# A change to a kernel

A Trainium2 kernel in raw Bass. Each change is traced through the code before it is run; then its result is given, and at the end why.

## The inputs

From the reference program:

~~~python
kernel_name = 'mk_gnn_preln_d4_gnn_r32_5d1252'
~~~

The reference program's inputs, by name, type and shape:

~~~text
x: float32 [3125, 128]
src: int32 [103125]
dst: int32 [103125]
edge_attr_16: float32 [103125, 16]
edge_type_8: int32 [103125]
L0_gnn_W: float32 [128, 256]
L0_gnn_b: float32 [256]
L2_gnn_W_rel: float32 [8, 128, 128]
L2_gnn_W_self_w: float32 [128, 128]
L2_gnn_W_self_b: float32 [128]
L3_gnn_W_lin: float32 [128, 128]
L3_gnn_W_edge: float32 [128, 16]
L3_gnn_att_src: float32 [1, 4, 32]
L3_gnn_att_dst: float32 [1, 4, 32]
L3_gnn_att_edge: float32 [1, 4, 32]
L3_gnn_bias: float32 [128]
L3_gnn_ln_gamma: float32 [128]
L3_gnn_ln_beta: float32 [128]
~~~

## The kernel

This version passes the check below. Parts that the changes do not touch are left out, as marked.

~~~python
import concourse.bass as bass
from concourse import mybir
from contextlib import ExitStack
FP = mybir.dt.float32
BF = mybir.dt.bfloat16
F16 = mybir.dt.float16
U8 = mybir.dt.uint8
I32 = mybir.dt.int32
ALU = mybir.AluOpType
ACT = mybir.ActivationFunctionType
AX = mybir.AxisListType
PE = mybir.EngineType.PE
DVE = mybir.EngineType.DVE
P = 128
N = 3125
D = 128
E = 103125
H, C = 4, 32
ED = 16
R = 8
NB = 26
NPAD = NB * P
K = 26
IT = 31
T = K * IT
HK = K // 2
NQ = 7
RG = 4 * K
G = 8
GL = T - (G - 1) * RG
TAIL = E - (T - 1) * P
PAD_NODE = 25 * P - 1
ARENA = 6 * NPAD + 3 * K * ED + 3 * T * H
BIG = 1.0e37
EPS = 1e-5
W_ALL = 16 * 13
OF = {"gcn": 0, "rel": NB, "att": 2 * NB, "end": 3 * NB}
FULL = N // P
REST = N - FULL * P
NP = K // 2
W = 14
HI = 25
BW = HI * P
SLAB = (12 * P, 13 * P)
def mm(n):
    return n * T
class Ring:
    def __init__(self, name, sem, share):
        self.oh = sem(name + "_onehot_ready")
        self.mm = sem(name + "_tile_added")
        self.ix = sem(name + "_index_chunk_copied")
        self.share = share
        self.g = [sem(f"{name}_gathered{k}") for k in range(K // share)]
    def wait_gathered(self, eng, k, m, i):
        if k % self.share == 0:
            eng.wait_ge(self.g[k // self.share], 16 * self.share * (m * IT + i + 1))
def build(nc, x, src, dst, ea, et, w0, b0, wrel, wself, bself, wlin, wedge, attsrc, attdst, attedge,
          bias, gamma, beta, out):
    ctx = ExitStack()
    with ctx:
        def sb(name, shape, dt=FP):
            return ctx.enter_context(nc.sbuf_tensor(name, shape, dt))
        def sem(name):
            return ctx.enter_context(nc.semaphore(name))
        def dram(name, shape, dt=FP):
            return nc.dram_tensor(name, shape, dt, kind="Internal").ap()
        tab = [dram(f"tab{n}", (NPAD, D)) for n in (0, 1)]
        tab2 = dram("tab2", (NPAD * R, D))
        tab3 = dram("tab3", (NPAD, D))
        tabs = [tab[0], tab[1], tab2, tab3]
        block_lin = dram("block_lin", (T, 2), I32)
        src_lo_row = dram("src_lo_row", (T * P,), BF)
        dst_lo_row = dram("dst_lo_row", (T * P,), BF)
        ends = dram("ends", (5, H, T))
        carries = dram("carries", (2, H, T))
        X = sb("X", [P, NB, D])
        Hn = sb("Hn", [P, NB, D])
        arena = sb("arena", [P, ARENA])
        at = 0
        def carve(n):
            nonlocal at
            at += n
            assert at <= ARENA
            return arena[:, at - n:at]
        agg = carve(NPAD).rearrange("p (b d) -> p b d", d=D)
        cen = carve(NPAD).rearrange("p (b d) -> p b d", d=D)
        oh = carve(K * 256).rearrange("p (k w) -> p k w", w=256)
        xg = carve(K * D).rearrange("p (k d) -> p k d", d=D)
        xw = carve(K * D).rearrange("p (k d) -> p k d", d=D)
        ea_buf = carve(2 * K * ED).rearrange("p (s k f) -> p s k f", s=2, f=ED)
        ea_tmp = carve(K * ED).rearrange("p (k f) -> p k f", f=ED)
        EA = carve(T * H).rearrange("p (i h k) -> p i h k", h=H, k=K)
        SDZM = carve(2 * T * H)
        count = arena[:, ARENA - HI * BW // 4:ARENA].bitcast(U8).rearrange("p (b d) -> p b d", d=BW)
        parts = arena[:, NPAD:NPAD + 3 * NPAD // 2].bitcast(BF).rearrange("p (n d) -> p n d", n=3)
        left = arena[:, NPAD + 3 * NPAD // 2:3 * NPAD]
        slab_at = (0, SLAB[0] // 2)
        slabs = [left[:, slab_at[n]:slab_at[n] + SLAB[n] // 2].bitcast(BF) for n in range(2)]
        deg_row = arena[0:1, 0:BW]
        src_oh = arena[:, 2 * NPAD:2 * NPAD + K * P // 2].bitcast(BF).rearrange("p (k n) -> p k n", k=K)
        pair_at = (0, 2 * NPAD + K * P // 2)
        assert pair_at[1] + NP * HI * W // 2 + K <= ARENA - HI * BW // 4
        slo_buf = arena[:, pair_at[1] + NP * HI * W // 2:pair_at[1] + NP * HI * W // 2 + K]
        pair_oh = [arena[:, a:a + NP * HI * W // 2].bitcast(BF).rearrange("p (s n) -> p s n", s=NP) for a in pair_at]
        sq = oh.rearrange("p k w -> p (k w)")[:, 0:NPAD].rearrange("p (b d) -> p b d", d=D)
        t2_stage = xg.rearrange("p k d -> p (k d)")[:, 0:2 * R * D].rearrange("p (s n) -> p s n", s=2)
        at = 0
        SROW = IT * P
        zt = carve(SROW)
        brk = carve(SROW)
        dt_ = carve(SROW)
        fw = carve(SROW)
        bw = carve(SROW)
        ch = arena[0:H, 0:9 * T].rearrange("h (q t) -> h q t", t=T)
        at = NPAD
        rows = carve(4 * K * P // 2).bitcast(BF).rearrange("p (w s n) -> p w s n", w=2, s=2)
        ohs = carve(NQ * 2 * P).bitcast(BF).rearrange("p (s n) -> p s n", s=NQ)
        ohd = carve(NQ * 2 * P).bitcast(BF).rearrange("p (s n) -> p s n", s=NQ)
        hi_mask = carve(2 * K * NB).rearrange("p (s k b) -> p s k b", s=2, b=NB)
        prod = carve(2 * 4 * NB * H).rearrange("p (s n) -> p s n", s=2)
        sd_two = carve(2 * K * 2 * H).rearrange("p (s k w) -> p s k w", s=2, w=2 * H)
        at = NPAD * 2
        rows_i = [carve(G * P).bitcast(I32).rearrange("p (g e) -> p g e", e=P) for _ in range(3)]
        rows_f = [carve(G * P).rearrange("p (g e) -> p g e", e=P) for _ in range(5)]
        lo_i = carve(G * P).bitcast(I32).rearrange("p (g e) -> p g e", e=P)
        lo_b = [carve(G * P // 2).bitcast(BF).rearrange("p (g e) -> p g e", e=P) for _ in range(2)]
        rel = sb("rel", [P, T])
        hi = sb("hi", [P, T])
        idx = sb("idx", [P, T], I32)
        hidx = sb("hidx", [P, T], I32)
        idx_buf = sb("idx_buf", [P, K], I32)
        SD, ZM = (SDZM[:, n * T * H:(n + 1) * T * H].rearrange("p (i h k) -> p i h k", h=H, k=K) for n in range(2))
        code = sb("code", [P, T])
        slo = sb("slo", [P, T])
        base_row = sb("base_row", [1, T // 2], I32)
        base_f = arena[0:1, 2 * T:2 * T + T // 2]
# ... lines 137 to 148 left out
        part = sb("part", [P, 1])
        wide = sb("wide", [P, 256])
        wide_b = sb("wide_b", [P, 256], BF)
        ident = sb("ident", [P, P])
        ones = sb("ones", [P, P])
# ... lines 154 to 165 left out
        WR = sb("WR", [P, R, D])
        WSn = sb("WSn", [P, D])
        WS = sb("WS", [P, D])
        BS = sb("BS", [1, D])
        WLn = sb("WLn", [P, D])
        WL = sb("WL", [P, D + 2 * H])
        WE = sb("WE", [P, ED])
# ... lines 173 to 176 left out
        U = sb("U", [P, H, ED])
        vecs = sb("vecs", [P, 3, D])
        ssrc = sb("ssrc", [P, NB, H])
        sdst = sb("sdst", [P, NB + 1, H])
        den = sb("den", [P, NB, H])
# ... lines 182 to 194 left out
        ps = ctx.enter_context(nc.psum_tensor("ps", [P, 4096], FP))
        BK = 512
# ... lines 197 to 202 left out
        s_io = sem("iotas_written")
        s_v = sem("vector_steps")
        s_a = sem("scalar_steps")
        s_t = sem("index_turned")
        s_tc = sem("index_copied")
        s_scr = sem("index_scratch_written")
        s_b0 = sem("block_row_loaded")
        s_pe0 = sem("weights_turned")
        slow, main = Ring("slow", sem, HK), Ring("main", sem, 1)
        s_z = sem("psum_zeroed")
        s_acc_free = sem("psum_read")
        s_tabw = sem("table_written")
        s_tabr = sem("table_ready")
        s_ea = [sem(f"edge_attr_loaded{k}") for k in range(2)]
        s_eau = sem("edge_attr_used")
        s_xw = sem("rows_weighted")
        s_st = sem("block_staged")
        s_tp = sem("block_turned")
        s_lt = sem("turned_copied")
        s_mo = sem("block_multiplied")
        s_of = sem("block_taken")
        s_ae = sem("act_block_out")
        s_t2 = [sem(f"tab2_block_written{k}") for k in range(2)]
        s_row = [sem(f"lo_rows_loaded{k}") for k in range(2)]
        s_rowu = sem("lo_rows_used")
        s_qoh = sem("quad_onehots")
        s_qmm = sem("quad_picked")
        s_qd = sem("quad_reduced")
        s_pass_a = sem("pass_a_done")
        s_zs = sem("scores_staged")
        s_zt = sem("scores_turned")
        s_ztc = sem("scores_turned_copied")
        s_dt = sem("dst_rows_loaded")
        s_ends = sem("ends_moved")
        s_out = sem("out_written")
        s_et = sem("edge_term_steps")
        s_ae0 = sem("gelu_block")
        s_xb = sem("block_added")
        s_hm = sem("hi_mask_written")
        s_pr = sem("quad_steps")
        s_qd = sem("quad_psum_read")
        s_eb = sem("weights_staged")
        s_base = sem("pair_bases_loaded")
        s_bc = sem("pair_bases_spread")
        s_cnt0 = sem("counts_zeroed")
        s_po = sem("pair_onehots")
        s_so = sem("source_onehots")
        s_slo = sem("source_columns_copied")
        s_pm = sem("pair_multiplied")
        s_pa = sem("pair_added")
        s_sl = [sem(f"slab_ready{n}") for n in range(2)]
        s_su = [sem(f"slab_used{n}") for n in range(2)]
        s_tot = sem("degrees_turned")
        s_flag = sem("flag_written")
        s_sv = sem("vector_steps_slow")
        s_dense = sem("dense_sums_done")
        s_split = [sem(f"table_split{n}") for n in range(2)]
        s_tabs = sem("slow_table_ready")
        s_prod = sem("quad_masked")
        s_sdc = sem("two_blocks_read")
        s_rq = sem("reduced")
        s_ect = sem("ends_turned")
        s_held = sem("pool_waits_over")
        zmf = ZM[:, :, :, :].rearrange("p i h k -> p (i h k)")
        eaf = EA[:, :, :, :].rearrange("p i h k -> p (i h k)")
        ready = {m: sem("ready_" + m) for m in (
            "pads_set index_rows index_cols att weights c0 c0_var h0 ln0_sq ln0_std deg sqrt_deg table0 agg0 "
            "c1 c1_var ln1_sq ln1_std table1 c2 c2_var ln2_sq ln2_std h2 c3 c3_var ln3_sq ln3_std h3 table3 "
            "dst_pads ends_cols ends carries carries_read alpha exp c4 c4_var ln4_sq ln4_std elu_min elu_exp "
            "score_tables weights3 bases counted deg_row parts0 parts1 final").split()}
        block = ctx.enter_context(nc.Block())
        class Steps:
            def __init__(self, eng, s):
                self.eng, self.sem, self.n = eng, s, 0
            def __call__(self, ins):
                ins.then_inc(self.sem, 1)
                self.n += 1
                self.eng.wait_ge(self.sem, self.n)
        def take_flag(eng):
            eng.wait_ge(s_flag, 1)
            return eng.value_load(flag[0:1, 0:1], min_val=0, max_val=1)
        @block.sync
        def _(sp):
# ... lines 286 to 316 left out
            for g in range(G):
                n = RG if g < G - 1 else GL
                sp.dma_start(block_lin[g * RG:g * RG + n, :], b0_lin[0:n, g, :]).then_inc(s_scr, 16)
            for row, b in ((src_lo_row, lo_b[0]), (dst_lo_row, lo_b[1])):
# ... lines 321 to 328 left out
            def write_table(n, mark):
                sp.wait_ge(ready[mark], 1)
                sp.dma_start(tabs[n].rearrange("(b p) d -> p b d", p=P), agg[:, :, :]).then_inc(s_tabr, 16)
            def slow_table(n, mark):
                sp.wait_ge(ready[mark], 1)
                sp.dma_start(tabs[n].rearrange("(b p) d -> p b d", p=P), agg[:, :, :]).then_inc(s_tabs, 16)
# ... lines 335 to 338 left out
            t2 = tab2.rearrange("(b p r) d -> b p (r d)", p=P, r=R)
            with sp.Fori(0, NB // 2) as i:
                for s in range(2):
                    sp.wait_ge(s_of, OF["rel"] + 2 * i + s + 3)
                    sp.dma_start(t2[bass.ds(2 * i + s, 1), :, :].rearrange("o p n -> (o p) n"), t2_stage[:, s, :]).then_inc(s_t2[s], 16)
            def edge_chunk(i, s, tiles):
                sp.dma_start(ea_buf[:, s, 0:tiles, :],
                             ea[bass.ds(i * (K * P), tiles * P), :].rearrange("(k p) f -> p k f", p=P)
                             ).then_inc(s_ea[s], 16)
            with sp.Fori(0, IT // 2) as j:
                for s in range(2):
                    sp.wait_ge(s_eau, 2 * j + s + 1)
                    edge_chunk(2 * j + s, s, K)
            sp.wait_ge(s_eau, IT)
            edge_chunk(IT - 1, 0, K - 1)
            sp.dma_start(ea_buf[0:TAIL, 0, K - 1, :], ea[(T - 1) * P:E, :]).then_inc(s_ea[0], 16)
            write_table(3, "table3")
            def lo_rows(i, s):
                for w, row in enumerate((src_lo_row, dst_lo_row)):
                    sp.dma_start(rows[:, w, s, :], row[bass.ds(i * (K * P), K * P)]
                                 .rearrange("(o n) -> o n", o=1).broadcast_to([P, K * P])).then_inc(s_row[s], 16)
            sp.wait_ge(ready["table3"], 1)
            with sp.Fori(0, IT // 2) as j:
                for s in range(2):
                    sp.wait_ge(s_rowu, 2 * j + s + 1)
                    lo_rows(2 * j + s, s)
# ... lines 365 to 392 left out
        def _(pool):
# ... lines 394 to 397 left out
            pool.memset(zero_w[:, :], 0.0).then_inc(s_io, 1)
            pool.iota(io_c[:, :], [[1, HI * W]], base=0, channel_multiplier=0).then_inc(s_io, 1)
            pool.memset(ones_b[:, :], 1.0).then_inc(s_io, 1)
            pool.wait_ge(ready["index_cols"], 1)
            pool.wait_ge(s_scr, 16 * (G + 4))
            pool.memset(count.rearrange("p b d -> p (b d)").bitcast(I32), 0).then_inc(s_cnt0, 1)
            pool.wait_ge(ready["h0"], 1)
            pool.sem_inc(s_so, 1)
            with pool.Fori(0, IT) as i:
                pool.wait_ge(s_so, NP * i + 1)
                pool.tensor_copy(slo_buf[:, :], slo[:, bass.ds(i * K, K)]).then_inc(s_slo, 1)
                pool.wait_ge(s_slo, i + 1)
                pool.sem_inc(s_held, 1)
                for p in range(NP):
                    pool.wait_ge(s_pm, NP * i + p + 1)
                    pool.sem_inc(s_held, 1)
                    for k in (2 * p, 2 * p + 1):
                        last = pool.tensor_scalar(src_oh[:, k, :], wide_b[:, 0:P], slo_buf[:, k:k + 1], None, ALU.is_equal)
                    last.then_inc(s_so, 1)
            def gather(r, n, m, table, indices):
                with pool.Fori(0, IT) as i:
                    for half in range(2):
                        pool.wait_ge(r.mm, mm(n) + i * K + HK * (half + 1))
                        pool.sem_inc(s_held, 1)
                        pool.tensor_copy(idx_buf[:, half * HK:(half + 1) * HK],
                                         indices[:, bass.ds(i * K + half * HK, HK)]).then_inc(r.ix, 1)
                        pool.wait_ge(r.ix, 2 * IT * m + 2 * i + half + 1)
                        pool.sem_inc(s_held, 1)
                        for k in range(half * HK, (half + 1) * HK):
                            pool.indirect_dma_start(
                                out=xg[:, k, :], out_offset=None, in_=table,
                                in_offset=bass.IndirectOffsetOnAxis(ap=idx_buf[:, k:k + 1], axis=0)
                            ).then_inc(r.g[k // r.share], 16)
            fits = take_flag(pool)
            with pool.If(fits == 0):
                for n in range(2):
                    pool.wait_ge(s_tabs, 16 * (n + 1))
                    gather(slow, n + 1, n, tabs[n], idx)
            for t in s_t2:
                pool.wait_ge(t, 16 * (NB // 2))
            gather(main, 0, 0, tab2, hidx)
            pool.wait_ge(s_tabr, 16)
            pool.wait_ge(ready["alpha"], 1)
            gather(main, 1, 1, tab3, idx)
        @block.scalar
        def _(act):
            step = Steps(act, s_a)
            def mark(name):
                act.sem_inc(ready[name], 1)
            def std(v_mark, name):
                act.wait_ge(ready[v_mark], 1)
                step(act.activation(sq, cen, ACT.Square))
                mark(name + "_sq")
                act.wait_ge(ready[v_mark + "_var"], 1)
                step(act.activation(st[:, 3, :], st[:, 2, :], ACT.Sqrt))
                mark(name + "_std")
            def turn_blocks(n, source, mark_v, mm_used):
                act.wait_ge(ready[mark_v], 1)
                def pair(i, first=False):
# ... lines 457 to 466 left out
                    if n == 1:
                        for s in range(2):
                            act.wait_ge(s_mo, NB + 2 * i + s + 1)
                            if not first:
                                act.wait_ge(s_t2[s], 16 * i)
                            act.activation(t2_stage[:, s, 512:1024],
                                           ps[:, (3 * s + 1) * BK:(3 * s + 2) * BK], ACT.Copy).then_inc(s_ae, 1)
                pair(0, True)
                with act.Fori(1, NB // 2) as i:
                    pair(i)
            act.sem_inc(s_ztc, 2)
            def cast_slabs(n):
                with act.Fori(0, HI) as b:
                    act.wait_ge(s_su[0], n * HI + b + 1)
                    act.activation(slabs[0], count[:, bass.ds(b, 1), 0:SLAB[0]].rearrange("p o d -> p (o d)"),
                                   ACT.Copy).then_inc(s_sl[0], 1)
# ... lines 483 to 501 left out
            def out_z(i, s):
                act.wait_ge(s_zt, i + 1)
                act.activation(zt[0:RG, bass.ds(i * P, P)], ps[0:RG, s * BK:s * BK + P], ACT.Copy).then_inc(s_ztc, 1)
            def out_m(i, s):
                act.wait_ge(s_zt, IT + i + 1)
                act.activation(ZM[:, bass.ds(i, 1), :, :].rearrange("p o h k -> p (o h k)"),
                               ps[:, s * BK:s * BK + RG], ACT.Copy).then_inc(s_ztc, 1)
# ... lines 509 to 532 left out
        def _(dve):
            step = Steps(dve, s_v)
            def mark(name):
                dve.sem_inc(ready[name], 1)
            def tt(o, a, b, op):
                step(dve.tensor_tensor(o, a, b, op))
            def ts(o, a, s1, s2, op0, op1=None):
                if op1 is None:
                    step(dve.tensor_scalar(o, a, s1, None, op0))
                else:
                    step(dve.tensor_scalar(o, a, s1, s2, op0, op1))
            def split3(parts, a, left):
                for n in range(3):
                    source = a if n == 0 else left
                    step(dve.tensor_copy(parts[:, n, :], source))
                    if n < 2:
                        tt(left, source, parts[:, n, :], ALU.subtract)
            def across(ap, n=D):
                return ap.unsqueeze(2).broadcast_to([ap.shape[0], ap.shape[1], n])
            def layernorm(name, mark_c):
                source = X if name != "ln4" else agg
                step(dve.tensor_reduce(st[:, 0, :], source[:, :, :], AX.X, ALU.add))
                ts(st[:, 1, :], st[:, 0, :], 1.0 / D, None, ALU.mult)
                tt(cen, source[:, :, :], across(st[:, 1, :]), ALU.subtract)
                mark(mark_c)
                dve.wait_ge(ready[name + "_sq"], 1)
                step(dve.tensor_reduce(st[:, 0, :], sq, AX.X, ALU.add))
                ts(st[:, 2, :], st[:, 0, :], 1.0 / D, EPS, ALU.mult, ALU.add)
                mark(mark_c + "_var")
                dve.wait_ge(ready[name + "_std"], 1)
                step(dve.reciprocal(st[:, 5, :], st[:, 3, :]))
                tt(cen, cen, across(st[:, 5, :]), ALU.mult)
            dve.sem_inc(s_of, 2)
            dve.sem_inc(s_qd, 7)
            dve.sem_inc(s_pa, NP)
            dve.sem_inc(s_eau, 2)
            dve.sem_inc(s_rowu, 2)
            for n in range(3):
                step(dve.memset(rows_i[n][:, :, :], 0 if n == 2 else PAD_NODE))
            step(dve.memset(X[:, :, :], 0.0))
            step(dve.memset(b0_row[:, :, :, :], 0))
            mark("pads_set")
            step(dve.memset(head[:, :], 0.0))
            for h in range(H):
                step(dve.memset(head[h * C:(h + 1) * C, h:h + 1], 1.0))
# ... lines 578 to 580 left out
            step(dve.tensor_copy(part[:, :], io_p[:, :]))
            step(dve.tensor_copy(wide[:, :], io_w[:, :]))
            step(dve.tensor_copy(wide_b[:, :], io_w[:, :]))
            ts(ident[:, :], wide[:, 0:P], part[:, 0:1], None, ALU.is_equal)
            dve.wait_ge(s_rows, 16 * 9)
            di, si, ti = (r[0:RG, :, :] for r in rows_i)
# ... lines 587 to 605 left out
            mark("index_rows")
            for n, o in enumerate((rel, idx, hidx, hi, code)):
                for g in range(G):
                    m = RG if g < G - 1 else GL
# ... lines 610 to 622 left out
            tt(inside[:, :], inside[:, :], in_tmp, ALU.mult)
            step(dve.scalar_tensor_tensor(code[:, :], hi[:, :], float(W), code[:, :], ALU.mult, ALU.add))
            step(dve.scalar_tensor_tensor(code[:, :], code[:, :], 1.0, inside[:, :], ALU.add, ALU.mult))
            ts(code[:, :], code[:, :], 1.0, None, ALU.subtract)
# ... lines 627 to 644 left out
            def onehots(r, n, i, k):
                if k % HK == 0:
                    dve.wait_ge(r.mm, mm(n) + i * K + k + HK)
                dve.tensor_scalar(oh[:, k, :], wide[:, :], rel[:, bass.ds(i * K + k, 1)], None,
                                  ALU.is_equal).then_inc(r.oh, 1)
            def load_bases(i, p):
                n = min(4, NP - p)
                return nc.values_load_multi_w_load_instructions(
                    base_row[0:1, bass.ds(i * NP + p, n)],
                    engines=(DVE,), min_val=0, max_val=N - 1,
                    skip_runtime_bounds_check_because="destinations are nodes")[1]
            def pair_onehots(i, p):
                dve.wait_ge(s_pm, NP * i + p + 1)
                for k in (2 * p, 2 * p + 1):
                    last = dve.tensor_scalar(pair_oh[k % 2][:, p, :], wide_c[:, :], code[:, bass.ds(i * K + k, 1)], None,
                                             ALU.is_equal)
                last.then_inc(s_po, 1)
            def add_pair(i, p, regs):
                dve.wait_ge(s_pm, NP * i + p + 1 + NP)
                dve.wait_ge(s_pa, NP * i + p + NP)
                window = count[:, :, bass.ds(regs[p % 4], W)]
                dve.tensor_tensor(window, window, ps[:, (p % 8) * BK:(p % 8) * BK + HI * W].rearrange("p (b w) -> p b w", w=W),
                                  ALU.add).then_inc(s_pa, 1)
            dve.wait_ge(s_cnt0, 1)
            with dve.Fori(0, IT) as i:
                for p in range(NP + 2):
                    if p < NP:
                        pair_onehots(i, p)
                    if p >= 2:
                        if (p - 2) % 4 == 0:
                            regs = load_bases(i, p - 2)
                        add_pair(i, p - 2, regs)
            dve.wait_ge(s_pa, NP + T // 2)
            mark("counted")
            def cast_slabs(n, done):
                with dve.Fori(0, HI) as b:
                    dve.wait_ge(s_su[1], n * HI + b + 1)
                    dve.tensor_copy(slabs[1], count[:, bass.ds(b, 1), SLAB[0]:BW].rearrange("p o d -> p (o d)")
                                    ).then_inc(s_sl[1], 1)
                dve.wait_ge(s_dense, done)
            cast_slabs(0, 1)
            step(dve.tensor_copy(deg_row, ps[0:1, 0:BW]))
            mark("deg_row")
            step(dve.tensor_reduce(total[:, :], deg_row, AX.X, ALU.add))
            step(dve.tensor_scalar(flag[:, :], total[:, :], float(E), None, ALU.is_equal))
            dve.wait_ge(s_tot, 1)
            step(dve.tensor_copy(deg[:, :], small[:, 0:NB]))
            dve.sem_inc(s_flag, 1)
            fits = take_flag(dve)
            with dve.If(fits == 0):
                with dve.Fori(0, IT) as i:
                    for k in range(K):
                        onehots(slow, 0, i, k)
# ... lines 698 to 733 left out
            def edge_term(i, s):
                for h in range(H):
                    c = 2 * h
                    dve.tensor_tensor(ea_tmp, ea_buf[:, s, :, :],
                                      U[:, h, :].unsqueeze(1).broadcast_to([P, K, ED]), ALU.mult).then_inc(s_et, 1)
                    dve.wait_ge(s_et, 8 * i + c + 1)
                    dve.tensor_reduce(EA[:, bass.ds(i, 1), h, :].rearrange("p o k -> p (o k)"), ea_tmp, AX.X, ALU.add).then_inc(s_et, 1)
                    dve.wait_ge(s_et, 8 * i + c + 2)
                dve.sem_inc(s_eau, 1)
            def take_sums(factor):
                tt(agg, acc[:, 0:NPAD].rearrange("p (b d) -> p b d", d=D), across(factor), ALU.mult)
# ... lines 745 to 763 left out
            def take_relations(i, first=False):
                for s in range(2):
                    dve.wait_ge(s_mo, NB + 2 * i + s + 1)
                    if not first:
                        dve.wait_ge(s_t2[s], 16 * i)
                    dve.tensor_copy(cen[:, bass.ds(2 * i + s, 1), :].rearrange("p o d -> p (o d)"),
                                    ps[:, (3 * s + 2) * BK:(3 * s + 2) * BK + D]).then_inc(s_xb, 1)
                    dve.tensor_copy(t2_stage[:, s, 0:512], ps[:, 3 * s * BK:(3 * s + 1) * BK]).then_inc(s_xb, 1)
                    dve.wait_ge(s_xb, NB + 4 * i + 2 * s + 2)
                    dve.wait_ge(s_ae, 2 * i + s + 1)
                    dve.sem_inc(s_of, 1)
            take_relations(0, True)
            with dve.Fori(1, NB // 2) as i:
                take_relations(i)
            with dve.Fori(0, IT // 2) as j:
                for s in range(2):
                    for k in range(K):
# ... lines 781 to 794 left out
            mark("h3")
            with dve.Fori(0, NB // 2) as i:
                for s in range(2):
                    b = bass.ds(2 * i + s, 1)
# ... lines 799 to 801 left out
                    dve.tensor_copy(sdst[:, b, :].rearrange("p o d -> p (o d)"), o[:, D:D + H]).then_inc(s_xb, 1)
                    dve.tensor_copy(ssrc[:, b, :].rearrange("p o d -> p (o d)"), o[:, D + H:D + 2 * H]).then_inc(s_xb, 1)
                    dve.wait_ge(s_xb, 3 * NB + 6 * i + 3 * s + 3)
                    dve.sem_inc(s_of, 1)
            dve.wait_ge(s_of, OF["end"] + 2)
            mark("table3")
            split3(ssrc3, ssrc[:, :, :].rearrange("p b h -> p (b h)"), split_tmp[:, 0:NB * H])
            split3(sdst3, sdst[:, :, :].rearrange("p b h -> p (b h)"), split_tmp[:, :])
            mark("score_tables")
            def build(i, q, s):
                n = 4 if q < NQ - 1 else 2
                cols = slice(q * 4 * P, q * 4 * P + n * P)
                for o, w in ((ohs, 0), (ohd, 1)):
                    ins = dve.tensor_scalar(o[:, q, 0:n * P], rows[:, w, s, cols], part[:, 0:1], None, ALU.is_equal)
                ins.then_inc(s_qoh, 1)
            def pick(i, q, s):
                n = 4 if q < NQ - 1 else 2
                dve.wait_ge(s_qmm, NQ * i + q + 1)
                bank = ps[:, q * BK:(q + 1) * BK]
                pr = prod[:, q % 2, 0:n * NB * H].rearrange("p (k b h) -> p k b h", b=NB, h=H)
                dve.tensor_tensor(pr, bank[:, 0:n * NB * H].rearrange("p (k b h) -> p k b h", b=NB, h=H),
                                  hi_mask[:, s, 4 * q:4 * q + n, :].unsqueeze(3).broadcast_to([P, n, NB, H]),
                                  ALU.mult).then_inc(s_prod, 1)
                dve.tensor_copy(sd_two[:, s, 4 * q:4 * q + n, :],
                                bank[:, 4 * NB * H:4 * NB * H + n * 2 * H].rearrange("p (k w) -> p k w", w=2 * H)).then_inc(s_qd, 1)
                dve.wait_ge(s_prod, NQ * i + q + 1)
                dve.tensor_reduce(ZM[:, bass.ds(i, 1), :, 4 * q:4 * q + n].rearrange("p o h k -> p (o k) h"),
                                  pr.rearrange("p k b h -> p k h b"), AX.X, ALU.add).then_inc(s_rq, 1)
            def pass_a_step(i, s, j, more=True):
                dve.tensor_tensor(hi_mask[:, s, :, :],
                                  hi[:, bass.ds(i * K, K)].unsqueeze(2).broadcast_to([P, K, NB]),
                                  wide[:, 0:NB].unsqueeze(1).broadcast_to([P, K, NB]), ALU.is_equal).then_inc(s_hm, 1)
                dve.tensor_scalar(in_block[:, s, 0, :], rel[:, bass.ds(i * K, K)], float(P), None, ALU.is_lt).then_inc(s_hm, 1)
                dve.tensor_scalar(in_block[:, s, 1, :], rel[:, bass.ds(i * K, K)], float(P), None, ALU.is_ge).then_inc(s_hm, 1)
                if more:
                    dve.wait_ge(s_row[1 - s], 32 * (j + s) + 32)
                dve.wait_ge(s_hm, 3 * i + 3)
                for q in range(NQ):
                    pick(i, q, s)
                    if more:
                        build(i + 1, q, 1 - s)
                dve.wait_ge(s_qd, NQ * (i + 2))
                two = sd_two[:, s, :, :].rearrange("p k (w h) -> p w h k", w=2)
                for w in range(2):
                    dve.tensor_tensor(two[:, w], two[:, w],
                                      in_block[:, s, w, :].unsqueeze(1).broadcast_to([P, H, K]), ALU.mult).then_inc(s_pr, 1)
                if more:
                    dve.wait_ge(s_qoh, NQ * (i + 2))
                    dve.sem_inc(s_rowu, 1)
                dve.wait_ge(s_pr, 3 * i + 2)
                dve.tensor_tensor(SD[:, bass.ds(i, 1), :, :].rearrange("p o h k -> p (o h) k"),
                                  two[:, 0], two[:, 1], ALU.add).then_inc(s_pr, 1)
            dve.wait_ge(s_row[0], 32)
            for q in range(NQ):
                build(0, q, 0)
            dve.wait_ge(s_qoh, NQ)
            dve.sem_inc(s_rowu, 1)
            with dve.Fori(0, IT // 2) as j:
                for s in range(2):
                    pass_a_step(2 * j + s, s, j)
            pass_a_step(IT - 1, 0, IT // 2, more=False)
            dve.wait_ge(s_pr, 3 * IT)
            dve.wait_ge(s_rq, 7 * IT)
            dve.wait_ge(s_tabr, 16)
            tt(EA[:, :, :, :], EA[:, :, :, :], ZM[:, :, :, :], ALU.add)
            step(dve.memset(dt_.bitcast(I32)[0:RG, (IT - 1) * P:IT * P], PAD_NODE))
            mark("dst_pads")
            def from_scores(i, s):
                return dve.tensor_copy(stage[:, s, 0:RG], EA[:, bass.ds(i, 1), :, :].rearrange("p o h k -> p (o h k)"))
            def from_maxima(i, s):
                return dve.tensor_copy(stage[0:RG, s, :], bw[0:RG, bass.ds(i * P, P)])
            def stage_all(copy, base):
                for s in range(2):
                    copy(s, s).then_inc(s_zs, 1)
                with dve.Fori(1, IT // 2) as j:
                    for s in range(2):
                        dve.wait_ge(s_zt, base + 2 * j + s - 1)
                        copy(2 * j + s, s).then_inc(s_zs, 1)
                dve.wait_ge(s_zt, base + IT - 2)
                copy(IT - 1, 0).then_inc(s_zs, 1)
# ... lines 882 to 897 left out
            step(dve.tensor_tensor_scan(bw[0:RG, ::-1], brk[0:RG, ::-1], zt[0:RG, ::-1], -BIG, ALU.add, ALU.max))
            step(dve.tensor_copy(ends_sb[:, 0, :].unsqueeze(2), f3[:, :, P - 1:P]))
            step(dve.tensor_copy(ends_sb[:, 1, :].unsqueeze(2), w3[:, :, 0:1]))
            tt(ends_sb[:, 2, :].unsqueeze(2), d3[:, :, 0:1], d3[:, :, P - 1:P], ALU.is_equal)
            step(dve.tensor_copy(ends_sb[:, 3, :].unsqueeze(2), d3[:, :, 0:1]))
            step(dve.tensor_copy(ends_sb[:, 4, :].unsqueeze(2), d3[:, :, P - 1:P]))
            mark("ends_cols")
            dve.wait_ge(s_ect, 1)
# ... lines 906 to 964 left out
            def over_blocks(n):
                return vecs[:, n, :].unsqueeze(1).broadcast_to([P, NB, D])
# ... lines 967 to 979 left out
        def _(pe):
# ... lines 981 to 1004 left out
            def load_blocks(i, k):
                return nc.values_load_multi_w_load_instructions(
                    b0_row[0:1, bass.ds(i, 1), k:k + 4, :].rearrange("p o k w -> p (o k w)"),
                    engines=(PE,), min_val=0, max_val=NB - 2,
                    skip_runtime_bounds_check_because="blocks are below NB - 1")[1]
            def zero_psum():
                for b in range(8):
                    last = pe.matmul(ps[:, b * BK:(b + 1) * BK], zero_w[:, :], zeros[:, :], start=True, stop=True)
            def add_block(k, b, w, kind):
                one = oh[:, k, w * P:(w + 1) * P]
                if kind == "count":
                    return pe.matmul(small[:, bass.ds(b + w, 1)], one, ones[:, 0:1],
                                     start=False, stop=False, skip_group_check=True)
                last = pe.matmul(acc[:, bass.ds(b * P + w * P, P)], one, (xw if kind == "weighted" else xg)[:, k, :],
                                 start=False, stop=False, skip_group_check=True)
                if kind == "weighted":
                    last = pe.matmul(small[:, bass.ds(b * (3 * H) + w * (3 * H), 3 * H)],
                                     oh_b[:, k, w * P:(w + 1) * P], e3_buf[:, k // HK, k % HK, :],
                                     start=False, stop=False, skip_group_check=True)
                return last
# ... lines 1025 to 1044 left out
            def with_counts(n, product):
                zero_psum()
                with pe.Fori(0, HI) as b:
                    row = nc.tensor.snap(b * P)
                    for h in range(2):
                        pe.wait_ge(s_sl[h], n * HI + b + 1)
                        last = product(h, row)
                        last.then_inc(s_su[h], 1)
            def degrees(h, row):
                for c in range(0, SLAB[h], BK):
                    n = min(BK, SLAB[h] - c)
                    o = h * SLAB[0] + c
                    last = pe.matmul(ps[0:1, o:o + n], ones_b[:, :], slabs[h][:, c:c + n], start=False, stop=False,
                                     skip_group_check=True)
                return last
            def sums(h, row):
                for c in range(0, SLAB[h], P):
                    o = h * SLAB[0] + c
                    for m in range(3):
                        last = pe.matmul(acc[:, o:o + P], slabs[h][:, c:c + P], parts[:, m, bass.ds(row, P)],
                                         start=False, stop=False, skip_group_check=True)
                return last
            def sum_neighbours(n):
                with pe.If(fits > 0):
                    pe.wait_ge(ready[f"parts{n}"], 1)
                    with_counts(n + 1, sums)
                    pe.drain().then_inc(s_dense, 1)
                with pe.If(fits == 0):
                    add_tiles(slow, n + 1, n, "rows")
            def multiply_blocks(n, bank_of, product):
                with pe.Fori(0, NB // 2) as i:
                    for s in range(2):
                        pe.wait_ge(s_st, NB * n + 2 * i + s + 1)
                        pe.transpose(turned[s], stage[:, s, :], ident[:, :]).then_inc(s_tp, 1)
                    for s in range(2):
                        pe.wait_ge(s_lt, NB * n + 2 * i + s + 1)
                        pe.wait_ge(s_of, NB * n + 2 * i + s + 1)
                        product(s, bank_of * s * BK).then_inc(s_mo, 1)
            def gcn(s, o):
                pe.matmul(ps[:, o:o + 2 * D], ones[0:1, :], B0[:, :], start=True, stop=False)
                return pe.matmul(ps[:, o:o + 2 * D], lt[:, s, :], W0[:, :], start=False, stop=True)
            def relations(s, o):
                for c in range(2):
                    pe.matmul(ps[:, o + c * BK:o + (c + 1) * BK], lt[:, s, :],
                              WR[:, 4 * c:4 * c + 4, :].rearrange("p r d -> p (r d)"), start=True, stop=True)
                pe.matmul(ps[:, o + 2 * BK:o + 2 * BK + D], ones[0:1, :], BS[:, :], start=True, stop=False)
                return pe.matmul(ps[:, o + 2 * BK:o + 2 * BK + D], lt[:, s, :], WS[:, :], start=False, stop=True)
            def attention(s, o):
                return pe.matmul(ps[:, o:o + D + 2 * H], lt[:, s, :], WL[:, :], start=True, stop=True)
            with pe.Fori(0, IT) as i:
                for p in range(NP):
                    pe.wait_ge(s_so, NP * i + p + 2)
                    pe.wait_ge(s_po, NP * i + p + 1)
                    free = NP * i + p + 1 + (8 if p < NP - 8 else 0 if p < 8 else NP - 8)
                    pe.wait_ge(s_pa, free)
                    for k in range(2):
                        last = pe.matmul(ps[:, (p % 8) * BK:(p % 8) * BK + HI * W], src_oh[:, 2 * p + k, :],
                                         pair_oh[k][:, p, :], start=(k == 0), stop=(k == 1))
                    last.then_inc(s_pm, 1)
            pe.wait_ge(ready["counted"], 1)
            with_counts(0, degrees)
# ... lines 1106 to 1126 left out
            pe.wait_ge(s_of, OF["end"] + 2)
            with pe.Fori(0, IT) as i:
                for q in range(NQ):
                    n = 4 if q < NQ - 1 else 2
                    regs = load_blocks(i, 4 * q)
                    pe.wait_ge(s_qoh, NQ * i + q + 1)
                    pe.wait_ge(s_qd, NQ * i + q + 1)
                    for kk in range(n):
                        o = q * BK + kk * NB * H
                        for part3 in range(3):
                            pe.matmul(ps[:, o:o + NB * H], ohs[:, q, kk * P:(kk + 1) * P], ssrc3[:, part3, :],
                                      start=(part3 == 0), stop=(part3 == 2))
                        o = q * BK + 4 * NB * H + kk * 2 * H
                        b = nc.tensor.snap(regs[2 * kk] * H)
                        for part3 in range(3):
                            last = pe.matmul(ps[:, o:o + 2 * H], ohd[:, q, kk * P:(kk + 1) * P],
                                             sdst3[:, part3, bass.ds(b, 2 * H)], start=(part3 == 0), stop=(part3 == 2))
                    last.then_inc(s_qmm, 1)
            def turn(base, cols):
                def one(i, s):
                    pe.wait_ge(s_zs, base + i + 1)
                    pe.wait_ge(s_ztc, base + i + 1)
                    if cols:
                        pe.transpose(ps[0:RG, s * BK:s * BK + P], stage[:, s, 0:RG], ident[:, :]).then_inc(s_zt, 1)
                    else:
                        pe.transpose(ps[:, s * BK:s * BK + RG], stage[0:RG, s, :], ident[0:RG, 0:RG]).then_inc(s_zt, 1)
                with pe.Fori(0, IT // 2) as j:
                    for s in range(2):
                        one(2 * j + s, s)
                one(IT - 1, 0)
            pe.wait_ge(s_qd, NQ + NQ * IT)
            turn(0, True)
            pe.wait_ge(ready["ends_cols"], 1)
# ... lines 1160 to 1169 left out
_INS = ['x', 'src', 'dst', 'edge_attr_16', 'edge_type_8', 'L0_gnn_W', 'L0_gnn_b', 'L2_gnn_W_rel', 'L2_gnn_W_self_w',
        'L2_gnn_W_self_b', 'L3_gnn_W_lin', 'L3_gnn_W_edge', 'L3_gnn_att_src', 'L3_gnn_att_dst', 'L3_gnn_att_edge',
        'L3_gnn_bias', 'L3_gnn_ln_gamma', 'L3_gnn_ln_beta']
_OUTS = [((3125, 128), 'float32')]
def kernel(**inputs):
# ... lines 1175 to 1180 left out
    for name in _INS:
        a = _np.ascontiguousarray(inputs[name])
        arrays[f"in_{name}_dram"] = a
        args.append(nc.dram_tensor(f"in_{name}_dram", a.shape, _mybir.dt.from_np(a.dtype), kind="ExternalInput").ap())
    for i, (shape, dtype) in enumerate(_OUTS):
        dt = _mybir.dt.from_np(_np.dtype(dtype))
        args.append(nc.dram_tensor(f"out_{i}_dram", shape, dt, kind="ExternalOutput").ap())
# ... lines 1188 to 1192 left out
~~~

## The check

Each version is built for the chip and then run in the instruction-level simulator with its race detector on. The run must end, and the outputs must be finite and agree with the reference within bounds. A version can fail by a data race, a semaphore race, a deadlock, NaN or inf, wrong values, a read of memory that it has not written, or a refusal by the build. The simulator fills memory that was never written with NaN and refuses most reads of bytes that still belong to an earlier tile. The race detector takes semaphore waits and drains, with what follows from them, as order. Queue order serves between TensorE's matmuls and transposes, except in the row-tile case below; on another engine it does not order a compute instruction's write after an earlier compute instruction's read, whatever the distance. It also counts as data races, when nothing orders them, two engines on one PSUM bank and 32-partition quadrant, reads included; two matmuls from different row tiles of one tiling mode into one bank and quadrant; and two Pool instructions in which different Q7 cores both read or both write the same 16 partitions, the cores being counted from each operand's start partition. A wait on an engine's compute instruction covers its earlier compute instructions. Most reads of SBUF or PSUM bytes last written under another tensor's name are refused, padding included.

## Change 1, to the kernel above

~~~diff
--- before.py
+++ after.py
@@ -25,6 +25,7 @@
 T = K * IT
 HK = K // 2
 NQ = 7
+NM = 4
 RG = 4 * K
 G = 8
 GL = T - (G - 1) * RG
@@ -41,6 +42,7 @@
 W = 14
 HI = 25
 BW = HI * P
+BY_DVE = (4, 10)
 SLAB = (12 * P, 13 * P)
 def mm(n):
     return n * T
@@ -67,6 +69,7 @@
         tab = [dram(f"tab{n}", (NPAD, D)) for n in (0, 1)]
         tab2 = dram("tab2", (NPAD * R, D))
         tab3 = dram("tab3", (NPAD, D))
+        score_tab = dram("score_tab", (NPAD, H))
         tabs = [tab[0], tab[1], tab2, tab3]
         block_lin = dram("block_lin", (T, 2), I32)
         src_lo_row = dram("src_lo_row", (T * P,), BF)
@@ -116,9 +119,10 @@
         rows = carve(4 * K * P // 2).bitcast(BF).rearrange("p (w s n) -> p w s n", w=2, s=2)
         ohs = carve(NQ * 2 * P).bitcast(BF).rearrange("p (s n) -> p s n", s=NQ)
         ohd = carve(NQ * 2 * P).bitcast(BF).rearrange("p (s n) -> p s n", s=NQ)
-        hi_mask = carve(2 * K * NB).rearrange("p (s k b) -> p s k b", s=2, b=NB)
+        hi_mask = carve(2 * 4 * NM * NB).rearrange("p (s k b) -> p s k b", s=2, b=NB)
         prod = carve(2 * 4 * NB * H).rearrange("p (s n) -> p s n", s=2)
         sd_two = carve(2 * K * 2 * H).rearrange("p (s k w) -> p s k w", s=2, w=2 * H)
+        sg = carve((NQ - NM) * 4 * H).rearrange("p (q k h) -> p q k h", k=4, h=H)
         at = NPAD * 2
         rows_i = [carve(G * P).bitcast(I32).rearrange("p (g e) -> p g e", e=P) for _ in range(3)]
         rows_f = [carve(G * P).rearrange("p (g e) -> p g e", e=P) for _ in range(5)]
@@ -209,9 +213,6 @@
         s_b0 = sem("block_row_loaded")
         s_pe0 = sem("weights_turned")
         slow, main = Ring("slow", sem, HK), Ring("main", sem, 1)
-        s_z = sem("psum_zeroed")
-        s_acc_free = sem("psum_read")
-        s_tabw = sem("table_written")
         s_tabr = sem("table_ready")
         s_ea = [sem(f"edge_attr_loaded{k}") for k in range(2)]
         s_eau = sem("edge_attr_used")
@@ -227,8 +228,6 @@
         s_rowu = sem("lo_rows_used")
         s_qoh = sem("quad_onehots")
         s_qmm = sem("quad_picked")
-        s_qd = sem("quad_reduced")
-        s_pass_a = sem("pass_a_done")
         s_zs = sem("scores_staged")
         s_zt = sem("scores_turned")
         s_ztc = sem("scores_turned_copied")
@@ -258,8 +257,10 @@
         s_dense = sem("dense_sums_done")
         s_split = [sem(f"table_split{n}") for n in range(2)]
         s_tabs = sem("slow_table_ready")
+        s_stab = sem("score_table_ready")
+        s_sgi = sem("score_indices_copied")
+        s_sg = [sem(f"scores_gathered{q}") for q in range(NQ - NM)]
         s_prod = sem("quad_masked")
-        s_sdc = sem("two_blocks_read")
         s_rq = sem("reduced")
         s_ect = sem("ends_turned")
         s_held = sem("pool_waits_over")
@@ -352,6 +353,8 @@
             sp.wait_ge(s_eau, IT)
             edge_chunk(IT - 1, 0, K - 1)
             sp.dma_start(ea_buf[0:TAIL, 0, K - 1, :], ea[(T - 1) * P:E, :]).then_inc(s_ea[0], 16)
+            sp.wait_ge(ready["table3"], 1)
+            sp.dma_start(score_tab.rearrange("(b p) h -> p b h", p=P), ssrc[:, :, :]).then_inc(s_stab, 16)
             write_table(3, "table3")
             def lo_rows(i, s):
                 for w, row in enumerate((src_lo_row, dst_lo_row)):
@@ -409,6 +412,9 @@
                 pool.wait_ge(s_slo, i + 1)
                 pool.sem_inc(s_held, 1)
                 for p in range(NP):
+                    if p in BY_DVE:
+                        pool.sem_inc(s_so, 1)
+                        continue
                     pool.wait_ge(s_pm, NP * i + p + 1)
                     pool.sem_inc(s_held, 1)
                     for k in (2 * p, 2 * p + 1):
@@ -436,6 +442,20 @@
             for t in s_t2:
                 pool.wait_ge(t, 16 * (NB // 2))
             gather(main, 0, 0, tab2, hidx)
+            pool.wait_ge(s_stab, 16)
+            with pool.Fori(0, IT) as i:
+                for q in range(NM, NQ):
+                    n = 4 if q < NQ - 1 else 2
+                    pool.wait_ge(s_rq, NQ * i + q + 1)
+                    pool.sem_inc(s_held, 1)
+                    pool.tensor_copy(idx_buf[:, 4 * q:4 * q + n], idx[:, bass.ds(i * K + 4 * q, n)]).then_inc(s_sgi, 1)
+                    pool.wait_ge(s_sgi, (NQ - NM) * i + q - NM + 1)
+                    pool.sem_inc(s_held, 1)
+                    for k in range(n):
+                        pool.indirect_dma_start(
+                            out=sg[:, q - NM, k, :], out_offset=None, in_=score_tab,
+                            in_offset=bass.IndirectOffsetOnAxis(ap=idx_buf[:, 4 * q + k:4 * q + k + 1], axis=0)
+                        ).then_inc(s_sg[q - NM], 16)
             pool.wait_ge(s_tabr, 16)
             pool.wait_ge(ready["alpha"], 1)
             gather(main, 1, 1, tab3, idx)
@@ -565,6 +585,7 @@
             dve.sem_inc(s_of, 2)
             dve.sem_inc(s_qd, 7)
             dve.sem_inc(s_pa, NP)
+            dve.sem_inc(s_rq, NQ)
             dve.sem_inc(s_eau, 2)
             dve.sem_inc(s_rowu, 2)
             for n in range(3):
@@ -656,6 +677,8 @@
             def pair_onehots(i, p):
                 dve.wait_ge(s_pm, NP * i + p + 1)
                 for k in (2 * p, 2 * p + 1):
+                    if p in BY_DVE:
+                        dve.tensor_scalar(src_oh[:, k, :], wide_b[:, 0:P], slo[:, bass.ds(i * K + k, 1)], None, ALU.is_equal)
                     last = dve.tensor_scalar(pair_oh[k % 2][:, p, :], wide_c[:, :], code[:, bass.ds(i * K + k, 1)], None,
                                              ALU.is_equal)
                 last.then_inc(s_po, 1)
@@ -812,25 +835,32 @@
                 n = 4 if q < NQ - 1 else 2
                 cols = slice(q * 4 * P, q * 4 * P + n * P)
                 for o, w in ((ohs, 0), (ohd, 1)):
+                    if w == 0 and q >= NM:
+                        continue
                     ins = dve.tensor_scalar(o[:, q, 0:n * P], rows[:, w, s, cols], part[:, 0:1], None, ALU.is_equal)
                 ins.then_inc(s_qoh, 1)
             def pick(i, q, s):
                 n = 4 if q < NQ - 1 else 2
                 dve.wait_ge(s_qmm, NQ * i + q + 1)
                 bank = ps[:, q * BK:(q + 1) * BK]
-                pr = prod[:, q % 2, 0:n * NB * H].rearrange("p (k b h) -> p k b h", b=NB, h=H)
-                dve.tensor_tensor(pr, bank[:, 0:n * NB * H].rearrange("p (k b h) -> p k b h", b=NB, h=H),
-                                  hi_mask[:, s, 4 * q:4 * q + n, :].unsqueeze(3).broadcast_to([P, n, NB, H]),
-                                  ALU.mult).then_inc(s_prod, 1)
+                if q < NM:
+                    pr = prod[:, q % 2, :].rearrange("p (k b h) -> p k b h", b=NB, h=H)
+                    dve.tensor_tensor(pr, bank[:, 0:4 * NB * H].rearrange("p (k b h) -> p k b h", b=NB, h=H),
+                                      hi_mask[:, s, 4 * q:4 * q + 4, :].unsqueeze(3).broadcast_to([P, 4, NB, H]),
+                                      ALU.mult).then_inc(s_prod, 1)
                 dve.tensor_copy(sd_two[:, s, 4 * q:4 * q + n, :],
                                 bank[:, 4 * NB * H:4 * NB * H + n * 2 * H].rearrange("p (k w) -> p k w", w=2 * H)).then_inc(s_qd, 1)
-                dve.wait_ge(s_prod, NQ * i + q + 1)
-                dve.tensor_reduce(ZM[:, bass.ds(i, 1), :, 4 * q:4 * q + n].rearrange("p o h k -> p (o k) h"),
-                                  pr.rearrange("p k b h -> p k h b"), AX.X, ALU.add).then_inc(s_rq, 1)
+                scores = ZM[:, bass.ds(i, 1), :, 4 * q:4 * q + n].rearrange("p o h k -> p (o k) h")
+                if q < NM:
+                    dve.wait_ge(s_prod, NM * i + q + 1)
+                    dve.tensor_reduce(scores, pr.rearrange("p k b h -> p k h b"), AX.X, ALU.add).then_inc(s_rq, 1)
+                else:
+                    dve.wait_ge(s_sg[q - NM], 16 * n * (i + 1))
+                    dve.tensor_copy(scores, sg[:, q - NM, 0:n, :]).then_inc(s_rq, 1)
             def pass_a_step(i, s, j, more=True):
                 dve.tensor_tensor(hi_mask[:, s, :, :],
-                                  hi[:, bass.ds(i * K, K)].unsqueeze(2).broadcast_to([P, K, NB]),
-                                  wide[:, 0:NB].unsqueeze(1).broadcast_to([P, K, NB]), ALU.is_equal).then_inc(s_hm, 1)
+                                  hi[:, bass.ds(i * K, 4 * NM)].unsqueeze(2).broadcast_to([P, 4 * NM, NB]),
+                                  wide[:, 0:NB].unsqueeze(1).broadcast_to([P, 4 * NM, NB]), ALU.is_equal).then_inc(s_hm, 1)
                 dve.tensor_scalar(in_block[:, s, 0, :], rel[:, bass.ds(i * K, K)], float(P), None, ALU.is_lt).then_inc(s_hm, 1)
                 dve.tensor_scalar(in_block[:, s, 1, :], rel[:, bass.ds(i * K, K)], float(P), None, ALU.is_ge).then_inc(s_hm, 1)
                 if more:
@@ -861,7 +891,7 @@
                     pass_a_step(2 * j + s, s, j)
             pass_a_step(IT - 1, 0, IT // 2, more=False)
             dve.wait_ge(s_pr, 3 * IT)
-            dve.wait_ge(s_rq, 7 * IT)
+            dve.wait_ge(s_rq, NQ + NQ * IT)
             dve.wait_ge(s_tabr, 16)
             tt(EA[:, :, :, :], EA[:, :, :, :], ZM[:, :, :, :], ALU.add)
             step(dve.memset(dt_.bitcast(I32)[0:RG, (IT - 1) * P:IT * P], PAD_NODE))
@@ -1133,7 +1163,7 @@
                     pe.wait_ge(s_qd, NQ * i + q + 1)
                     for kk in range(n):
                         o = q * BK + kk * NB * H
-                        for part3 in range(3):
+                        for part3 in range(3 if q < NM else 0):
                             pe.matmul(ps[:, o:o + NB * H], ohs[:, q, kk * P:(kk + 1) * P], ssrc3[:, part3, :],
                                       start=(part3 == 0), stop=(part3 == 2))
                         o = q * BK + 4 * NB * H + kk * 2 * H
~~~

### Trace

1. The hunks in order.
- `NM = 4`: the quad count that keeps the matmul pick. `BY_DVE = (4, 10)`: pairs whose source one-hots move to VectorE.
- `score_tab`: DRAM (3328, 4).
- Arena: `hi_mask` goes from 26 to 16 tiles per slot; new `sg`, 3x4x4 fp32.
- Semaphores: `s_z`, `s_acc_free`, `s_tabw`, the first `s_qd`, `s_pass_a`, `s_sdc` removed; `s_stab`, `s_sgi`, `s_sg[0..2]` added.
- SP: one DMA `ssrc` -> `score_tab` before `write_table(3)`.
- Pool one-hot loop: p in (4, 10) only does `pool.sem_inc(s_so, 1)`.
- Pool: new score gather loop through `idx_buf` into `sg`.
- DVE: `s_rq` seeded with 7; `pair_onehots` writes `src_oh` for p in (4, 10); `build` skips `ohs` for q >= 4; `pick` copies `sg` for q >= 4; the `hi_mask` write is narrower; the final `s_rq` wait is raised.
- PE: score matmuls dropped for q >= 4.

2. Arena space. From `at = NPAD` = 3328: `rows` 6656 -> 9984, `ohs` -> 11776, `ohd` -> 13568, `hi_mask` 832 -> 14400, `prod` 832 -> 15232, `sd_two` 416 -> 15648, `sg` 48 -> 15696. The old end was 16168, so the carve shrinks. `sg` lies inside `xg` (13312 to 16640). Can an old `xg` gather or matmul still be live? `sg` is written only after `pool.wait_ge(s_stab, 16)`, which follows `ready["table3"]`, which follows the whole main-ring sum of layer 2. `fw` (11904 to 15872) overlaps it later, but only after DVE's wait for all of `s_rq`. Closed.

3. Removed semaphores. `s_z`, `s_acc_free`, `s_tabw`, `s_pass_a` and `s_sdc` have no printed use. The second `s_qd = sem("quad_psum_read")` remains and is the one used.

4. `score_tab`. `ssrc` copies increment `s_xb`; DVE waits `3 * NB + 6 * i + 3 * s + 3` before `mark("table3")`, and SP waits for that mark. All 26x128 rows are written, so pad node 3199 is defined. `idx` selects `tab3` rows of the same node numbering, and `sg[p, q, k, h]` matches `ZM`'s partition and tile order. The values agree with the three-part bf16 sum to within rounding.

5. Score gather loop. Trip i=0: waits of 5, 6, 7 on `s_rq` are met by the seed 7. Trip i=1, q=4: 7+4+1 = 12, met exactly by the copy in `pick(0, 4)`, 7 plus five increments. Trip 30, q=6: 217, which is the copy of (29, 6). So `sg` and `idx_buf[:, 4q:4q+n]` are overwritten only after DVE read the previous scores, and DVE had waited `16 * n * (i + 1)`, the full count of those DMAs. `s_sgi` reaches 3i + q - 3, as waited. No cycle: DVE in trip i waits only on gathers released by trip i-1. The last wait is 7 + 217 = 224, the exact total.

6. First use of `idx_buf` after `gather(main, 0, ...)`: the earlier DMAs read it. Their completion reaches PE through the ring, then DVE, `table3`, SP and `s_stab`. Ordered. The later `gather(main, 1, ...)` starts after `alpha`, hence after all of `s_sg` was waited for.

7. `pick`. `s_prod` now rises 4 per trip, and the wait is `NM * i + q + 1`. Slot `q % 2` at q=2 overwrites what the q=0 reduce read; the wait on q=1's `s_prod` covers that earlier DVE reduce. At the next trip q=1 overwrites what the q=3 reduce read; `dve.wait_ge(s_qd, NQ * (i + 2))` covers it through the q=6 copy. `hi_mask` indices reach 15 of 16. For q >= 4 PE writes only columns 416 and up of the bank, and DVE reads only those. `ohs` is read only for q < 4. All consistent.

8. DVE's `src_oh` for p=4 and 10. Write after read: `dve.wait_ge(s_pm, NP * i + p + 1)` is the same wait that Pool used. Read by PE: `s_po` is raised by a later DVE instruction, so the new writes are covered. Operands: bf16 SBUF in and out, fp32 `[P, 1]` scalar `slo`, legal on VectorE. The write of `slo` itself is in lines left out; Pool already reads it.

9. `s_so`. PE waits `s_so >= NP * i + p + 2`. Trip i=0 increments: seed 1, p0 -> 2, p1 -> 3, p2 -> 4, p3 -> 5, each by `last.then_inc(s_so, 1)` on the completion of a Pool `tensor_scalar`. For p=4 the code is `pool.sem_inc(s_so, 1)` then `continue`, with no wait between it and the two `tensor_scalar` writes of p=3. Does the increment wait for p=3 to complete? In the Trainium skill (PSUM), semaphore ops are sequencer-only instructions, and the sequencer waits only for earlier engine instructions to be dispatched; an increment on a trailing one is not a completion signal. So the standalone increment can land first: 1 + p0 + p1 + p2 + the p4 increment = 5.

10. Consequence: PE's p=3 wait is `s_so >= 5`. It can be met either by p=3's completion or by the p=4 increment, while Pool is still writing `src_oh[:, 6:8, :]`. `s_po >= 4` comes from DVE and says nothing of Pool's write, and `s_pa` does not either.

11. Does another wait stand in the way? Pool's previous wait is `pool.wait_ge(s_pm, NP * i + p + 1)` for p=3, before those writes; the next is for p=5, after the increment. Neither waits for p=3's output. At p=10 the same happens against p=9: its wait 11 can be met by the p10 increment. Middle trip i=15: p=3's threshold is 200, and the previous completed total 196 + p0..p2 + p4 gives 200 as well. The last trip, i=30, repeats it. Elsewhere in the kernel a standalone increment follows a wait on the work it announces, for example `dve.wait_ge(s_et, 8 * i + c + 2)` before `dve.sem_inc(s_eau, 1)`; here none does.

12. The end of each trip is sound: p=12 ends by an engine increment, and `s_so >= NP * i + 1` at the next trip requires all thirteen.

13. Weighing. Gather, scores, arena and counts close. The open fault is the p=4 and p=10 increment, unordered with the preceding Pool increment, on a semaphore whose exact count PE relies on. It is present in the first trip, ahead of every other changed phase. The forecast is a semaphore race: a wait that two different increments can meet. A data race on `src_oh` is the same fault seen from memory and is the runner-up. The remaining doubt is whether the detector treats a Pool `sem_inc` as ordered behind Pool's earlier instructions.

Verdict before the run: it fails with a semaphore race (chance of passing: 17 in 100).

### Result

The version produced NaN or inf.

~~~text
NonfiniteError: arena has 28 nan elements, 0.1708984375%
~~~

## Trying a fix

Step 9 found it. The message's 28 NaN in `arena`, 0.1708984375%, imply a 16384-element read, the size of one 128 by 128 `src_oh` tile; the likely old contents are the squares in `sq`. PE's count must contain only completed Pool pairs, since `s_po` covers pairs 4 and 10.

~~~diff
--- before.py
+++ after.py
@@ -44,4 +44,5 @@
 BW = HI * P
 BY_DVE = (4, 10)
+BY_POOL = NP - len(BY_DVE)
 SLAB = (12 * P, 13 * P)
 def mm(n):
@@ -408,5 +409,5 @@
             pool.sem_inc(s_so, 1)
             with pool.Fori(0, IT) as i:
-                pool.wait_ge(s_so, NP * i + 1)
+                pool.wait_ge(s_so, BY_POOL * i + 1)
                 pool.tensor_copy(slo_buf[:, :], slo[:, bass.ds(i * K, K)]).then_inc(s_slo, 1)
                 pool.wait_ge(s_slo, i + 1)
@@ -414,5 +415,4 @@
                 for p in range(NP):
                     if p in BY_DVE:
-                        pool.sem_inc(s_so, 1)
                         continue
                     pool.wait_ge(s_pm, NP * i + p + 1)
@@ -1124,5 +1124,6 @@
             with pe.Fori(0, IT) as i:
                 for p in range(NP):
-                    pe.wait_ge(s_so, NP * i + p + 2)
+                    if p not in BY_DVE:
+                        pe.wait_ge(s_so, BY_POOL * i + p - sum(d < p for d in BY_DVE) + 2)
                     pe.wait_ge(s_po, NP * i + p + 1)
                     free = NP * i + p + 1 + (8 if p < NP - 8 else 0 if p < 8 else NP - 8)
~~~

Every `s_so` increment after the seed now comes from a completed Pool `tensor_scalar`, eleven per trip. In trip 0 PE waits for 5 at p=3, 6 at p=5, 10 at p=9, 11 at p=11 and 12 at p=12; the next trip starts at 12. Pairs 4 and 10 rest on `s_po`. The risk is a left-out use of `s_so`, or a fault in the later score gather that the NaN hid; the counts printed there close. Chance of passing: 86 in 100.

The patched version passed the check.

The pass confirms the repaired `s_so` count; it shows neither which tile was read early nor that its contents were squares; the patched version was not run on a chip. The patch cures the fault and gives up nothing: VectorE keeps pairs 4 and 10. "must contain only completed Pool pairs" is too strong: an increment for those pairs could stay if Pool first awaited its earlier writes.

## Why change 1 failed

The deciding rule is in the Trainium skill (PSUM): an increment by a sequencer-only instruction is no completion signal for engine work dispatched before it that is neither awaited nor drained first. Before the change each increment of `s_so` after the seed rode on a Pool `tensor_scalar`, whose completion covers Pool's earlier ones, so PE's count could not run ahead. A chip is exposed too, with NaN or finite wrong counts (not run).

The trace in hindsight. Steps 9 to 11 reached the cause, but step 13 chose the wrong symptom. It ranked the semaphore race first without asking what `src_oh` holds when PE reads early. Step 2 weighed the overlap of `sg` alone. The printed `sq = oh.rearrange(...)`, with `oh` carved at `2 * NPAD` like `src_oh`, puts fp32 squares under a bf16 view. A low half read as bf16 is NaN for 254 of 65536 patterns, so NaN was foreseeable.

Step 10 is too narrow: "It can be met either by p=3's completion or by the p=4 increment" supposes p=0 to p=2 complete. The early increment puts the count one ahead for the unfinished pairs before it. Seed 1 plus the p=4 increment already makes 2, which is p=0's wait; nothing in the code orders p=10's increment behind the writes of p=5 to p=9 either.

Its sums for the arena, 200 at i=15 and 224 for `s_rq` hold on recount, and the patched version's pass brought no second fault to light.

To carry over. When work moves to another engine and a bare semaphore increment fills its place in a count, check that the earlier work counted there is awaited or drained first. Then look up what the early reader would find in the buffer, aliases and dtype included, to predict the symptom.
